# A change to a kernel

A Trainium2 kernel in raw Bass. Each change is traced through the code before it is run; then its result is given, and at the end why.

## The inputs

From the reference program:

~~~python
kernel_name = 'mk_vit_tower_d1_tok_img512_r4_a8257f'
~~~

The reference program's inputs, by name, type and shape:

~~~text
x: float32 [64, 3, 224, 224]
L0_tok_W: float32 [128, 2352]
L0_tok_b: float32 [128]
L0_tok_class_token: float32 [1, 128]
L0_tok_pos_embed: float32 [65, 128]
L0_attn_w_qkv: float32 [384, 128]
L0_attn_w_agg: float32 [128, 128]
L0_attn_b_agg: float32 [128]
L0_ffn_router_w: float32 [128, 4]
L0_ffn_router_b: float32 [4]
L0_ffn_enc_w1: float32 [4, 128, 256]
L0_ffn_enc_b1: float32 [4, 256]
L0_ffn_enc_w2: float32 [4, 256, 256]
L0_ffn_enc_b2: float32 [4, 256]
L0_ffn_enc_g: float32 [4, 256]
L0_ffn_enc_beta: float32 [4, 256]
L0_ffn_attn_in_w: float32 [4, 256, 768]
L0_ffn_attn_in_b: float32 [4, 768]
L0_ffn_attn_out_w: float32 [4, 256, 256]
L0_ffn_attn_out_b: float32 [4, 256]
L0_ffn_lstm_wi_f: float32 [4, 256, 1024]
L0_ffn_lstm_wh_f: float32 [4, 256, 1024]
L0_ffn_lstm_b_f: float32 [4, 1024]
L0_ffn_lstm_wi_b: float32 [4, 256, 1024]
L0_ffn_lstm_wh_b: float32 [4, 256, 1024]
L0_ffn_lstm_b_b: float32 [4, 1024]
L0_ffn_sig_w1: float32 [4, 512, 256]
L0_ffn_sig_b1: float32 [4, 256]
L0_ffn_sig_w2: float32 [4, 256, 256]
L0_ffn_sig_b2: float32 [4, 256]
L0_ffn_tan_w1: float32 [4, 512, 256]
L0_ffn_tan_b1: float32 [4, 256]
L0_ffn_tan_w2: float32 [4, 256, 256]
L0_ffn_tan_b2: float32 [4, 256]
L0_ffn_dec_w1: float32 [4, 256, 256]
L0_ffn_dec_b1: float32 [4, 256]
L0_ffn_dec_w2: float32 [4, 256, 128]
L0_ffn_dec_b2: float32 [4, 128]
L0_ffn_dec_g: float32 [4, 128]
L0_ffn_dec_beta: float32 [4, 128]
~~~

## The kernel

This version passes the check below. Parts that the changes do not touch are left out, as marked.

~~~python
from contextlib import ExitStack
import concourse.bass as bass
from concourse import mybir
F32 = mybir.dt.float32
F16 = mybir.dt.float16
I32 = mybir.dt.int32
ALU = mybir.AluOpType
ACT = mybir.ActivationFunctionType
AX = mybir.AxisListType
ds = bass.ds
P = 128
IMAGES, CHANNELS, GRID, PATCH = 64, 3, 8, 28
ROWS = CHANNELS * PATCH
SIDE = GRID * PATCH
SEQ = GRID * GRID + 1
TOKENS = IMAGES * SEQ
# ... lines 17 to 20 left out
HEAD = 16
EPS = 1e-5
BASE = 4
SCALE = HEAD ** -0.5
GROUP = 4
UNIT = GROUP * SEQ
WIDE = 416
WSTEPS = TOKENS // WIDE
# ... lines 29 to 35 left out
assert WSTEPS * WIDE == TOKENS and (WSTEPS - DEPTH) % RING == 0
def semaphores(nc, ctx, tag=""):
    made = []
    def sem(name):
        made.append(ctx.enter_context(nc.semaphore(tag + name)))
        return made[-1]
    return sem, made
def open_block(nc, ctx, made):
    def clear():
        with nc.Block() as block:
            @block.sync
            def _(sp):
                for s in made:
                    sp.sem_clear(s)
    ctx.callback(clear)
    with nc.Block() as block:
        @block.sync
        def _(sp):
            for s in made:
                sp.sem_inc(s, BASE)
    return ctx.enter_context(nc.Block())
def wide_steps(eng, body):
    for k in range(DEPTH):
        body(k, k % RING, lambda j, k=k: j <= k)
    with eng.Fori(0, (WSTEPS - DEPTH) // RING) as i:
# ... lines 61 to 64 left out
def make_identity(pool, tile, zeroed, done):
    pool.memset(tile[:, :], 0.0).then_inc(zeroed, 1)
    pool.wait_ge(zeroed, BASE + 1)
    pool.affine_select(out=tile[:, :], in_=tile[:, :], compare_op=ALU.not_equal, fill=1.0, base=0,
                       pattern=[[-1, P]], channel_multiplier=1).then_inc(done, 1)
# ... lines 70 to 84 stand in the diff
        cls = sb("cls", [P, 1])
        clsp = sb("clsp", [P, 1])
# ... lines 87 to 121 stand in the diff
            pe.wait_ge(id_done, BASE + 1)
            w_view = w_rows[:, :].rearrange("p (r q) -> p r q", q=PATCH)
            for g in range(turns):
                if g >= 4:
                    pe.wait_ge(kept, BASE + g - 3)
                for j in range(4):
                    m = pe.transpose(ps[0:ROWS, g % 4, j * P:(j + 1) * P], w_view[:, :, 4 * g + j], ident[:, :])
                m.then_inc(turned, 1)
            pe.wait_ge(consts, BASE + 48)
            pe.wait_ge(kept, BASE + turns)
            pe.transpose(ps[:, 0, 0:SEQ], pos_rows[:, :], ident[0:SEQ, 0:SEQ]).then_inc(turned, 1)
# ... lines 133 to 154 stand in the diff
            dve.tensor_tensor(clsp[:, :], cls[:, :], pos[:, 0:1], ALU.mult).then_inc(cls_done, 1)
# ... lines 156 to 169 stand in the diff
        sem, made = semaphores(nc, ctx, tag)
        center = sb("center", [P, P])
        mean = sb("mean", [P, P])
        eps = sb("eps", [P, 1])
# ... lines 174 to 179 left out
        squared, varied, rooted = sem("squared"), sem("varied"), sem("rooted")
        inverted, normed, spilled = sem("inverted"), sem("normed"), sem("spilled")
        block = open_block(nc, ctx, made)
        @block.gpsimd
        def _(pool):
            pool.memset(mean[:, :], 1.0 / P).then_inc(ready, 1)
            pool.memset(eps[:, :], EPS).then_inc(ready, 1)
            pool.memset(center[:, :], -1.0 / P).then_inc(zero, 1)
            pool.wait_ge(zero, BASE + 1)
            pool.affine_select(out=center[:, :], in_=center[:, :], compare_op=ALU.not_equal, fill=1.0 - 1.0 / P,
                               base=0, pattern=[[-1, P]], channel_multiplier=1).then_inc(ready, 1)
            def body(k, slot, live):
                par = slot % 2
                if add is not None and live(0):
                    at = ds(k * WIDE, WIDE)
                    pool.tensor_tensor(src[:, at], src[:, at], add[:, at], ALU.add).then_inc(added, 1)
                if live(2):
                    pool.wait_ge(inverted, BASE + k - 1)
                    pool.tensor_tensor(dst[:, ds((k - 2) * WIDE, WIDE)], xc[:, par, :], rs[:, par, :],
                                       ALU.mult).then_inc(normed, 1)
            wide_steps(pool, body)
        @block.tensor
        def _(pe):
            pe.wait_ge(ready, BASE + 3)
            def body(k, slot, live):
                par = slot % 2
                if live(0):
                    if add is not None:
                        pe.wait_ge(added, BASE + k + 1)
                    if live(2):
                        pe.wait_ge(copied, BASE + k - 1)
                    pe.matmul(ps[:, par, 0:WIDE], center[:, :], src[:, ds(k * WIDE, WIDE)],
                              start=True, stop=True).then_inc(centered, 1)
                if live(1):
                    pe.wait_ge(squared, BASE + k)
                    if live(3):
                        pe.wait_ge(rooted, BASE + k - 2)
                    pe.matmul(ps[:, 3 - par, 0:WIDE], mean[:, :], sq[:, 1 - par, :],
                              start=True, stop=True).then_inc(varied, 1)
            wide_steps(pe, body)
        @block.scalar
        def _(act):
            def body(k, slot, live):
                par = slot % 2
                if live(1):
                    act.wait_ge(varied, BASE + k)
                    if live(3):
                        act.wait_ge(inverted, BASE + k - 2)
                    act.activation(sd[:, 1 - par, :], ps[:, 3 - par, 0:WIDE], ACT.Sqrt,
                                   bias=eps[:, 0:1]).then_inc(rooted, 1)
                if live(0):
                    act.wait_ge(centered, BASE + k + 1)
                    if live(2):
                        act.wait_ge(normed, BASE + k - 1)
                    act.copy(xc[:, par, :], ps[:, par, 0:WIDE]).then_inc(copied, 1)
                    act.wait_ge(copied, BASE + k + 1)
                    act.activation(sq[:, par, :], xc[:, par, :], ACT.Square).then_inc(squared, 1)
            wide_steps(act, body)
        @block.vector
        def _(dve):
            def body(k, slot, live):
                par = slot % 2
                if live(1):
                    dve.wait_ge(rooted, BASE + k)
                    if live(3):
                        dve.wait_ge(normed, BASE + k - 2)
                    dve.reciprocal(rs[:, 1 - par, :], sd[:, 1 - par, :]).then_inc(inverted, 1)
            wide_steps(dve, body)
        if spill:
            @block.sync
            def _(sp):
                sp.wait_ge(normed, BASE + WSTEPS)
                sp.dma_start(spill[0], src[:, :]).then_inc(spilled, 16)
                sp.dma_start(spill[1], dst[:, :]).then_inc(spilled, 16)
                sp.wait_ge(spilled, BASE + 32)
class Attention:
# ... lines 256 to 259 left out
        sb = lambda name, shape, dt=F32: ctx.enter_context(nc.sbuf_tensor(tag + name, shape, dt))
        self.split = split
        self.passes = PASSES if split else ((0, 0),)
        sem = lambda name: make_sem(tag + name)
# ... lines 264 to 293 left out
        self.after = [self.order[s * per:(s + 1) * per] for s in range(self.steps)]
# ... lines 295 to 314 left out
    def pool_run(self, pool, base):
        C, n, NP = self.C, self.steps, self.pieces
        def mask_keys(unit, par, s, start):
            b, c = self.place(s)
            pool.wait_ge(self.piece_kept, BASE + unit * NP + self.index["k", c] + 1)
            pool.wait_ge(self.scored, BASE + unit * n + (0 if start else s - 1))
            if s < C:
                pool.tensor_tensor(
                    self.qc[:, s % 2],
                    self.q[:, par, c, 0:UNIT:SEQ].unsqueeze(2).broadcast_to([P, GROUP, self.CLS]),
                    self.mask[:, :].unsqueeze(1).broadcast_to([P, GROUP, self.CLS]), ALU.mult).then_inc(self.class_masked, 1)
            pool.tensor_tensor(
                self.km[:, s % 2],
                self.k[:, par, c, b * SEQ:(b + 1) * SEQ].unsqueeze(1).broadcast_to([P, self.NH, SEQ]),
                self.mask[:, 0:self.NH].unsqueeze(2).broadcast_to([P, self.NH, SEQ]), ALU.mult).then_inc(self.keys_masked, 1)
        def norm(unit, s):
            pool.wait_ge(self.inverted, BASE + unit * n + s)
            v, k = (s - 1) % 4, self.slots(s - 1)
            pool.tensor_tensor(self.p[:, v, 0:k], self.p[:, v, 0:k],
                               self.ri[:, v, 0:k].unsqueeze(2).broadcast_to([P, k, SEQ]),
                               ALU.mult).then_inc(self.normed, 1)
# ... lines 336 to 346 left out
    def pe_piece(self, pe, ps, w_in, unit, par, idx):
        C = self.C
# ... lines 349 to 360 left out
    def pe_run(self, pe, base, ps, w_in, w_out, ident):
        C, n, NP = self.C, self.steps, self.pieces
        def behind(unit, par, s, first, pieces):
# ... lines 364 to 374 left out
            if s >= self.WEIGH or not first:
# ... lines 376 to 381 left out
                pe.wait_ge(self.piece_kept, BASE + (unit if own else unit - 1) * NP + self.index["v", b] + 1)
# ... lines 383 to 392 left out
        def unit_(unit, at, par, first, last):
            issued = 0
            for s in range(n):
                b, c = self.place(s)
                g = unit * n + s
                pe.wait_ge(self.piece_kept, BASE + unit * NP + self.index["q", c] + 1)
# ... lines 399 to 459 left out
    def dve_run(self, dve, base, ps, src, extra=None):
        n = self.steps
        def take(unit, at, par, before):
            dve.wait_ge(self.piece_done, BASE + before * self.pieces)
            now = src[:, :, ds(at * UNIT, UNIT)]
# ... lines 465 to 505 left out
    def act_piece(self, act, ps, bias_q, factor, unit, par, idx):
        C = self.C
# ... lines 508 to 510 left out
        if kind == "v":
            dst = self.v[:, par * GROUP + m, :, 0:4:3, :]
            now = bank[0:SEQ, 0:C * P].rearrange("p (j a d) -> p j a d", a=2, d=HEAD)
# ... lines 514 to 522 left out
    def act_run(self, act, base, ps, bias_q, bias_o, store_o, factor=1.0):
# ... lines 524 to 569 left out
def first_attention_stage(nc, ps, io, z, out, ident):
    with ExitStack() as ctx:
        sb = lambda name, shape: ctx.enter_context(nc.sbuf_tensor(name, shape, F32))
        sem, made = semaphores(nc, ctx)
        att = Attention(nc, ctx, sem, "a1_", 1)
        rows = sb("a1_rows", [P, 4, HID])
        cols = sb("a1_cols", [P, 4, P])
        bias = sb("a1_bias", [P, 1])
        loaded, turned, kept = sem("a1_loaded"), sem("a1_w_turned"), sem("a1_w_kept")
        block = open_block(nc, ctx, made)
        w_in, w_out = cols[:, 0:3, :].rearrange("p a b -> p (a b)").unsqueeze(1).unsqueeze(1), cols[:, 3:4, :]
        @block.sync
        def _(sp):
            sp.dma_start(rows[:, 0:3, :], io["w_qkv"].rearrange("(a p) d -> p a d", p=P)).then_inc(loaded, 16)
            sp.dma_start(rows[:, 3, :], io["w_agg"]).then_inc(loaded, 16)
            sp.dma_start(bias[:, :], io["b_agg"].rearrange("(p a) -> p a", a=1)).then_inc(loaded, 16)
        @block.gpsimd
        def _(pool):
            att.pool_setup(pool)
            att.pool_run(pool, 0)
        @block.tensor
        def _(pe):
            pe.wait_ge(loaded, BASE + 48)
            for a in range(4):
                m = pe.transpose(ps[:, 0, a * P:(a + 1) * P], rows[:, a, :], ident[:, :])
            m.then_inc(turned, 1)
            pe.wait_ge(kept, BASE + 1)
            att.pe_run(pe, 0, ps, w_in, w_out, ident)
        @block.vector
        def _(dve):
            dve.wait_ge(turned, BASE + 1)
            dve.tensor_copy(cols[:, :, :], ps[:, 0, :].rearrange("p (a m) -> p a m", a=4)).then_inc(kept, 1)
            att.dve_run(dve, 0, ps, z[:, :].unsqueeze(1))
        @block.scalar
        def _(act):
            def store(at, m, bank, b):
                return act.activation(out[:, ds(at * UNIT, UNIT)], bank, ACT.Identity, bias=b)
            act.wait_ge(att.v_zeroed, BASE + 1)
            act.wait_ge(loaded, BASE + 48)
            att.act_run(act, 0, ps, None, bias, store)
def front(nc, ps, io, h1_dram, z2_dram):
    with ExitStack() as ctx:
        sb = lambda name, shape: ctx.enter_context(nc.sbuf_tensor(name, shape, F32))
# ... lines 613 to 622 left out
def experts_stage(nc, ps, io, z2_dram, x_dram, peak_dram):
    with ExitStack() as ctx:
        sb = lambda name, shape: ctx.enter_context(nc.sbuf_tensor(name, shape, F32))
        sem, made = semaphores(nc, ctx)
# ... lines 627 to 657 left out
        h1 = sb("x_h1", [P, 2, KD, WIDE])
# ... lines 659 to 668 left out
        consts, z_in, id_zero, id_done, ones = (sem("x_consts"), sem("x_z_in"), sem("x_id_zero"), sem("x_id_done"),
# ... lines 670 to 674 left out
        squared, varied, rooted, inverted, h_ready = (sem("x_squared"), sem("x_varied"), sem("x_rooted"),
                                                      sem("x_inverted"), sem("x_h_ready"))
        saved = sem("x_saved")
        block = open_block(nc, ctx, made)
# ... lines 679 to 681 left out
        def _(sp):
            def load(e):
                sp.dma_start(raw_w1[:, :], io["enc_w1"][ds(e, 1)].rearrange("a k n -> (a k) n")).then_inc(raw_loaded, 16)
                for raw, name in ((raw_w2, "enc_w2"), (raw_in, "attn_in_w"), (raw_out, "attn_out_w")):
                    sp.dma_start(raw[:, :, :], io[name][ds(e, 1)].rearrange("a (k p) n -> p (a k) n", p=P)).then_inc(raw_loaded, 16)
            def save(e):
                sp.wait_ge(att.out_kept, BASE + (e + 1) * att.UNITS * KD)
                sp.dma_start(x_dram[ds(e, 1)].rearrange("a t f k b -> f (a t) (k b)"),
                             xo[:, :, :, :].rearrange("p t k b -> p t (k b)")).then_inc(saved, 16)
            load(0)
            sp.dma_start(z[:, :], z2_dram).then_inc(z_in, 16)
            with sp.Fori(0, EXPERTS - 1) as e:
                sp.wait_ge(w_low, BASE + e + 1)
                load(e + 1)
                save(e)
            save(EXPERTS - 1)
            sp.wait_ge(peaked, BASE + EXPERTS * att.UNITS)
            sp.dma_start(peak_dram, peak[:, :]).then_inc(saved, 16)
            sp.wait_ge(saved, BASE + 16 * (EXPERTS + 1))
        @block.gpsimd
        def _(pool):
            make_identity(pool, ident, id_zero, id_done)
            pool.memset(mean[:, :], 1.0 / D).then_inc(ones, 1)
            pool.memset(eps[:, :], EPS).then_inc(ones, 1)
            pool.memset(units[:, :], 1.0).then_inc(ones, 1)
            pool.wait_ge(id_done, BASE + 1)
            pool.wait_ge(ones, BASE + 3)
            att.pool_setup(pool)
            with pool.Fori(0, EXPERTS) as e:
                def body(k, slot, live):
                    par = slot % 2
                    if live(2):
                        pool.wait_ge(inverted, BASE + e * STEPS + k - 1)
                        pool.tensor_tensor(h[:, :, ds((k - 2) * WIDE, WIDE)], hc[:, (slot - 2) % RING],
                                           rs[:, par, :].unsqueeze(1).broadcast_to([P, KD, WIDE]),
                                           ALU.mult).then_inc(h_ready, 1)
                wide_steps(pool, body)
                att.pool_run(pool, e * att.UNITS)
        @block.tensor
        def _(pe):
# ... lines 722 to 776 left out
        def _(dve):
# ... lines 778 to 851 left out
        def _(act):
# ... lines 853 to 857 left out
            with act.Fori(0, EXPERTS) as e:
                act.wait_ge(prepared, BASE + e + 1)
                at = VECTORS["b1"][0]
                def body(k, slot, live):
                    par = slot % 2
                    at_ = e * STEPS + k
                    if live(0):
                        for m in range(KD):
# ... lines 866 to 868 left out
                            act.activation(h1[:, par, m, :], ps[:, m, 0:WIDE], ACT.Relu,
                                           bias=vec[:, at + m:at + m + 1]).then_inc(h1_kept, 1)
# ... lines 871 to 884 left out
                def store(at, m, bank, b):
                    dst = xo[:, :, m, ds(at * GROUP, GROUP)].rearrange("p t b -> p b t")
                    return act.activation(dst, bank.rearrange("p (b t) -> p b t", t=SEQ), ACT.Identity, bias=b)
                act.wait_ge(att.v_zeroed, BASE + 1)
                att.act_run(act, e * att.UNITS, ps, in_b, out_b, store, factor[:, 0:1])
def lstm_stage(nc, ps, io, x_dram, peak_dram, mem_dram):
# ... lines 891 to 893 left out
    TRIPS = (SEQ - 1) // 2
# ... lines 895 to 898 left out
    with ExitStack() as ctx:
        sb = lambda name, shape, dt=F32: ctx.enter_context(nc.sbuf_tensor(name, shape, dt))
        sem, made = semaphores(nc, ctx)
# ... lines 902 to 905 left out
        bias = sb("l_bias", [P, EXPERTS, G4])
# ... lines 907 to 926 left out
        bias_in, peak_in, id_zero, id_done, ones_done = [
# ... lines 928 to 932 left out
        summed, biased, gated, ig_done, fc_done, cell_done, squashed, h_done, turned, h_high, h_low = [
# ... lines 934 to 936 left out
        block = open_block(nc, ctx, made)
# ... lines 938 to 940 left out
        def load_x(sp, t, split):
            sp.wait_ge(x_low, BASE + split)
            for d in range(2):
                pos = t if d == 0 else SEQ - 1 - t
                src = x_dram[:, ds(pos, 1)].rearrange("e a f k b -> f (e a) (k b)")
                sp.dma_start(x[:, d].rearrange("p e k b -> p e (k b)"), src).then_inc(x_in, 16)
        def save_h(sp, t, e):
            sp.wait_ge(h_low, BASE + t * EXPERTS + e + 1)
            for d in range(2):
                pos = t if d == 0 else SEQ - 1 - t
# ... lines 951 to 953 left out
        def _(sp):
# ... lines 955 to 990 left out
        def _(pool):
            make_identity(pool, ident, id_zero, id_done)
            pool.wait_ge(id_done, BASE + 1)
            pool.memset(ones[:, :], 1.0).then_inc(ones_done, 1)
            for q in range(MATRICES):
                e, d, j = q // 4, q // 2 % 2, q % 2
                part = w[:, e, d, KD * j:KD * (j + 1)]
                pool.wait_ge(w_high, BASE + q + 1)
                pool.tensor_tensor(part[:, :, 1, :], stage[q % STAGES][:, :, :], part[:, :, 0, :],
                                   ALU.subtract).then_inc(w_low, 1)
        @block.tensor
        def _(pe):
            def products(t, e, first):
# ... lines 1004 to 1019 left out
                mm.then_inc(summed, 1)
            def turn(t, e):
                v = t * EXPERTS + e
                for x in (e, e + 1):
# ... lines 1024 to 1026 left out
                    mm.then_inc(turned, 1)
            PAR = lambda t, first: 0 if first else parity[0]
            parity = [0]
            pe.wait_ge(id_done, BASE + 1)
# ... lines 1031 to 1054 left out
        def _(dve):
            def low_x(t, par, e):
                dve.wait_ge(x_high, BASE + t * EXPERTS + e + 1)
                dve.scalar_tensor_tensor(out=xs[:, par, 1, :, e], in0=x[:, :, e], scalar=x_scale[:, e:e + 1],
                                         in1=xs[:, par, 0, :, e], op0=ALU.mult, op1=ALU.subtract).then_inc(x_low, 1)
# ... lines 1060 to 1066 left out
            dve.wait_ge(id_done, BASE + 1)
            for g in range(GROUPS):
                e, d = g // 2, g % 2
                rows = slice(d * HALF, (d + 1) * HALF)
                dve.tensor_reduce(most[:, g, 0:1], peak[:, e, :], AX.X, ALU.max).then_inc(measured, 1)
# ... lines 1072 to 1101 left out
            def update(t, e, first, par, last):
                v, z = t * EXPERTS + e, e % 2
                gz = gates[:, z, :]
                dve.wait_ge(summed, BASE + v + 1)
                if not first or e >= 2:
                    dve.wait_ge(h_done, BASE + v - 1)
                dve.scalar_tensor_tensor(
                    out=gz.rearrange("p (n c) -> p n c", n=2), in0=ps[:, 2 * z:2 * z + 2, :], scalar=unscale[:, e:e + 1],
                    in1=bias[:, e, :].rearrange("p (n c) -> p n c", n=2), op0=ALU.mult, op1=ALU.add).then_inc(biased, 1)
# ... lines 1111 to 1116 left out
                dve.wait_ge(gated, BASE + (v + 1) * 2)
                if first:
                    dve.tensor_tensor(cell[:, e, :], gz[:, 0:D], gz[:, 3 * D:4 * D], ALU.mult).then_inc(cell_done, 1)
                else:
                    dve.tensor_tensor(ig[:, :], gz[:, 0:D], gz[:, 3 * D:4 * D], ALU.mult).then_inc(ig_done, 1)
                    dve.tensor_tensor(cell[:, e, :], gz[:, D:2 * D], cell[:, e, :], ALU.mult).then_inc(fc_done, 1)
                    dve.wait_ge(ig_done, BASE + v - EXPERTS + 1)
                    dve.wait_ge(fc_done, BASE + v - EXPERTS + 1)
                    dve.tensor_tensor(cell[:, e, :], cell[:, e, :], ig[:, :], ALU.add).then_inc(cell_done, 1)
                dve.wait_ge(squashed, BASE + v + 1)
                if not first:
                    dve.wait_ge(turned, BASE + v - 3)
                dve.tensor_tensor(hid[:, e, :], gz[:, 2 * D:3 * D], tc[:, :], ALU.mult).then_inc(h_done, 1)
# ... lines 1130 to 1144 left out
        def _(act):
# ... lines 1146 to 1148 left out
            def keep_h(v, e, t):
                act.wait_ge(turned, BASE + v + 1)
# ... lines 1151 to 1153 left out
            def squash(t, e, par, last):
                v, z = t * EXPERTS + e, e % 2
                act.wait_ge(biased, BASE + v + 1)
                act.activation(gates[:, z, 0:3 * D], gates[:, z, 0:3 * D], ACT.Sigmoid).then_inc(gated, 1)
                act.activation(gates[:, z, 3 * D:4 * D], gates[:, z, 3 * D:4 * D], ACT.Tanh).then_inc(gated, 1)
# ... lines 1159 to 1164 left out
            for q in range(MATRICES):
# ... lines 1166 to 1170 left out
                act.copy(w[:, e, d, KD * j:KD * (j + 1), 0, :], stage[q % STAGES][:, :, :]).then_inc(w_high, 1)
# ... lines 1172 to 1189 left out
            with act.Fori(0, TRIPS - 1) as i:
                trip(i, False)
            trip(TRIPS - 1, True)
            keep_h(SEQ * EXPERTS - 2, EXPERTS - 2, SEQ - 1)
            keep_h(SEQ * EXPERTS - 1, EXPERTS - 1, SEQ - 1)
HEAD_VECTORS = dict(sig_b1=(0, KD), sig_b2=(2, KD), tan_b1=(4, KD), tan_b2=(6, KD), dec_b1=(8, KD), dec_b2=(10, 1),
                    dec_g=(11, 1), dec_beta=(12, 1))
NHEAD = 13
def head_stage(nc, ps, io, h1_dram, z2_dram, mem_dram, out):
    TC = 5
    W = TC * IMAGES
    CHUNKS = SEQ // TC
    with ExitStack() as ctx:
        sb = lambda name, shape, dt=F32: ctx.enter_context(nc.sbuf_tensor(name, shape, dt))
# ... lines 1204 to 1210 stand in the diff
            at += k * width
        raw = sb("h_raw", [P, 2, at])
        w = sb("h_w", [P, EXPERTS, 2, at], F16)
        OURS = PLACE["s2"][0]
# ... lines 1215 to 1232 left out
        rwb = sb("h_rwb", [P, EXPERTS, P])
# ... lines 1234 to 1236 left out
        mem = sb("h_mem", [P, 2, 2, TC, 2, KD, IMAGES], F16)
        rs1 = sb("h_rs1", [P, KD, W])
        rt1 = sb("h_rt1", [P, KD, W])
        rs1s, rt1s, ggs, rd1s = [sb(n, [P, 2, KD, W], F16) for n in ("h_rs1s", "h_rt1s", "h_ggs", "h_rd1s")]
        gs = sb("h_gs", [P, KD, W])
        gt = sb("h_gt", [P, KD, W])
        gg = sb("h_gg", [P, KD, W])
        rd1 = sb("h_rd1", [P, KD, W])
        dc = sb("h_dc", [P, EXPERTS, W])
        sq = sb("h_sq", [P, W])
        var = sb("h_var", [P, EXPERTS, W])
        y = sb("h_y", [P, EXPERTS, W])
        PAIRS_OUT = -(-TC // 2)
        acc = sb("h_acc", [P, PAIRS_OUT * P])
        logit = sb("h_logit", [P, EXPERTS, W])
        lg = sb("h_lg", [P, EXPERTS, W])
        lmax = sb("h_lmax", [P, W])
        lsum = sb("h_lsum", [P, W])
# ... lines 1255 to 1266 stand in the diff
                                    "w_low", "w_low2")]
        mem_in = [sem(f"h_mem_in{q}") for q in range(2)]
        out_done, vec_turned, vec_kept = sem("h_out_done"), sem("h_vec_turned"), sem("h_vec_kept")
        block = open_block(nc, ctx, made)
# ... lines 1271 to 1274 left out
        tiles = lambda a: a.rearrange("p (t b) -> p t b", b=IMAGES)
        major = lambda a: a.rearrange("p (b s) -> p s b", s=SEQ)
        @block.sync
        def _(sp):
            for name, (at, k) in HEAD_VECTORS.items():
                sp.dma_start(vec_rows[E * at:E * (at + k), :],
                             io[name].rearrange("e (k p) -> (e k) p", p=P)).then_inc(v_in, 16)
            sp.dma_start(rw[:, :], io["router_w"]).then_inc(v_in, 16)
            sp.dma_start(rb[:, :], io["router_b"].partition_broadcast(P)).then_inc(v_in, 16)
            def load_mem(c, e):
                for d in range(2):
                    sp.dma_start(mem[:, e % 2, d].rearrange("p t q k b -> p t (q k b)"),
                                 mem_dram[e, d][ds(c * TC, TC)].rearrange("t f q k b -> f t (q k b)")).then_inc(mem_in[e % 2], 16)
            NAMES = dict(s1="sig_w1", t1="tan_w1", d1="dec_w1", s2="sig_w2", t2="tan_w2", d2="dec_w2")
            for e in range(E):
                if e >= 2:
                    sp.wait_ge(w_low, BASE + e - 1)
                    sp.wait_ge(w_low2, BASE + e - 1)
                for name, (at, k, width) in PLACE.items():
                    sp.dma_start(raw[:, e % 2, at:at + k * width].rearrange("p (k n) -> p k n", n=width),
                                 io[NAMES[name]][e].rearrange("(k p) n -> p k n", p=P)).then_inc(raw_in[e % 2], 16)
# ... lines 1296 to 1302 stand in the diff
                load_mem(0, e)
            with sp.Fori(0, CHUNKS - 1) as i:
                for e in range(E):
                    sp.wait_ge(S["t1_done"], BASE + ((i + 1) * E + e - 1) * KD)
                    load_mem(i + 1, e)
        @block.gpsimd
        def _(pool):
            make_identity(pool, ident, id_zero, id_done)
            pool.memset(mean[:, :], 1.0 / P).then_inc(ones, 1)
            pool.memset(eps[:, :], EPS).then_inc(ones, 1)
            pool.memset(units[:, :], 1.0).then_inc(ones, 1)
            pool.memset(acc[:, :], 0.0).then_inc(ones, 1)
# ... lines 1315 to 1320 stand in the diff
                pool.wait_ge(S[name + "_high"], BASE + n + 1)
                pool.tensor_tensor(split[:, 1], scaled[:, :, :], split[:, 0], ALU.subtract).then_inc(S[name + "_split"], 1)
            def mix(c, e):
                n = c * (E - 1) + e
                if e == 1:
                    pool.wait_ge(S["turned"], BASE + c)
# ... lines 1327 to 1329 left out
                pool.tensor_tensor(acc[:, 0:W], y[:, 0, :] if e == 1 else acc[:, 0:W], y[:, e, :],
                                   ALU.add).then_inc(S["stepped"], 1)
            def finish(c):
                pool.wait_ge(S["stepped"], BASE + (c + 1) * (E - 1))
                pool.wait_ge(S["linverted"], BASE + c + 1)
                pool.tensor_tensor(acc[:, 0:W], acc[:, 0:W], linv[:, :], ALU.mult).then_inc(S["divided"], 1)
                pool.wait_ge(S["divided"], BASE + c + 1)
                pool.tensor_tensor(tiles(acc[:, 0:W]), tiles(acc[:, 0:W]), major(h1[:, :])[:, ds(c * TC, TC), :],
                                   ALU.add).then_inc(S["mixed"], 1)
            def chunk(c, first):
# ... lines 1340 to 1353 left out
            chunk(0, True)
            pool.wait_ge(h1_in, BASE + 16)
            with pool.Fori(0, CHUNKS - 1) as i:
                chunk(i + 1, False)
# ... lines 1358 to 1362 left out
        def _(pe):
            pe.wait_ge(ones, BASE + 3)
            pe.wait_ge(v_in, BASE + 16 * (len(HEAD_VECTORS) + 2))
            pe.wait_ge(id_done, BASE + 1)
# ... lines 1367 to 1369 left out
            for e in range(E):
                at, _ = HEAD_VECTORS["dec_b2"]
# ... lines 1372 to 1382 left out
            pe.wait_ge(id_done, BASE + 1)
            def group(name, e, banks, moving):
                at, nk, width = PLACE[name]
                for m, bank in enumerate(banks):
                    for k in range(nk):
                        for turn_, (a, b) in enumerate(PASSES):
                            here = at + k * width + m * P
                            mm = pe.matmul(ps[:, bank, 0:W], w[:, e, b, here:here + P], moving(k, a),
# ... lines 1391 to 1393 left out
            def decode(p, e, step):
# ... lines 1395 to 1400 left out
                else:
                    pe.wait_ge(S["squared"], BASE + p + 1)
                    pe.matmul(ps[:, 7, 0:W], mean[:, :], sq[:, :], start=True, stop=True).then_inc(S["var_done"], 1)
            def chunk(c, first):
                for e in range(E):
# ... lines 1406 to 1412 left out
                    if prev:
                        pe.wait_ge(S["logits_kept"], BASE + n)
                        pe.wait_ge(S["var_kept"], BASE + n - 1)
# ... lines 1416 to 1422 left out
                    pe.wait_ge(S["s1_split"], BASE + n + 1)
                    pe.wait_ge(S["t2_kept"], BASE + n * KD)
                    group("s2", e, (4, 5), part_of(rs1s))
                    if prev:
# ... lines 1427 to 1434 stand in the diff
                    group("t2", e, (4, 5), part_of(rt1s))
                if not first:
                    turn_out(c - 1, c * E + E - 1)
            def turn_out(c, variances):
                pe.wait_ge(S["mixed"], BASE + c + 1)
                pe.wait_ge(S["var_kept"], BASE + variances)
                for j in range(PAIRS_OUT):
                    mm = pe.transpose(ps[:, 7, j * P:(j + 1) * P], acc[:, j * P:(j + 1) * P], ident[:, :])
                mm.then_inc(S["turned"], 1)
            chunk(0, True)
            with pe.Fori(0, CHUNKS - 1) as i:
                chunk(i + 1, False)
            LAST = CHUNKS * E - 1
            pe.wait_ge(S["logits_kept"], BASE + LAST + 1)
            pe.wait_ge(S["var_kept"], BASE + LAST)
# ... lines 1450 to 1453 left out
        @block.vector
        def _(dve):
# ... lines 1456 to 1460 left out
            dve.tensor_copy(rwb[:, :, :], rw[:, :].unsqueeze(2).broadcast_to([P, E, P])).then_inc(prep, 1)
            dve.wait_ge(prep_pe, BASE + 1)
            at, _ = HEAD_VECTORS["dec_b2"]
            dve.tensor_tensor(b2c[:, :], vec[:, :, at], ps[:, 0, 0:E], ALU.subtract).then_inc(prep, 1)
            dve.wait_ge(vec_kept, BASE + len(HEAD_VECTORS))
            dve.wait_ge(id_done, BASE + 1)
# ... lines 1467 to 1470 left out
            for e in range(E):
                here = raw[:, e % 2]
                dve.wait_ge(raw_in[e % 2], BASE + (e // 2 + 1) * 16 * NW)
                at, k, width = PLACE["d2"]
                d2 = here[:, at:at + k * width].rearrange("p (k n) -> p k n", n=width)
                dve.tensor_reduce(d2_sum[:, :], d2, AX.X, ALU.add).then_inc(centred, 1)
                dve.wait_ge(centred, BASE + 3 * e + 1)
                dve.tensor_scalar(d2_mean[:, :], d2_sum[:, :], 1.0 / P, None, ALU.mult).then_inc(centred, 1)
                dve.wait_ge(centred, BASE + 3 * e + 2)
                dve.tensor_tensor(d2, d2, d2_mean[:, :].unsqueeze(2).broadcast_to([P, k, width]), ALU.subtract).then_inc(centred, 1)
                dve.wait_ge(centred, BASE + 3 * e + 3)
                for n, (at, k, width) in enumerate(PLACE.values()):
                    dve.tensor_reduce(most[:, e, n:n + 1], here[:, at:at + k * width], AX.X, ALU.max, apply_absolute_value=True)
                for n, name in enumerate(HIDDEN):
                    at, k = HEAD_VECTORS[name]
                    op = dve.tensor_reduce(most[:, e, NW + n:NW + n + 1], vec[:, e, at:at + k], AX.X, ALU.max,
# ... lines 1487 to 1495 left out
                then(dve.tensor_reduce(row_most[:, :], ps[0:NW + 3, 2, 0:P], AX.X, ALU.max))
                then(dve.tensor_scalar(diag[:, :], ident[0:NW + 3, 0:NW + 3], row_most[:, 0:1], None, ALU.mult), after=False)
                dve.wait_ge(most_shared, BASE + e + 1)
                then(dve.tensor_scalar(bound[:, 0:NW], ps[:, 3, 0:NW], TINY, None, ALU.max))
                then(dve.scalar_tensor_tensor(out=bound[:, NW:NW + 3], in0=bound[:, 0:3], scalar=2.0 * D, in1=ps[:, 3, NW:NW + 3],
                                              op0=ALU.mult, op1=ALU.add))
                then(dve.tensor_scalar(power[:, :].bitcast(I32), bound[:, :].bitcast(I32), EXPONENT, None, ALU.bitwise_and))
                then(dve.reciprocal(inv_power[:, :], power[:, :]))
                then(dve.tensor_scalar(w_scale[:, e, :], inv_power[:, 0:NW], TOP, None, ALU.mult), after=False)
                then(dve.tensor_scalar(r_scale[:, :], inv_power[:, NW:NW + 3], TOP, None, ALU.mult), after=False)
                then(dve.scalar_tensor_tensor(out=factor[:, e, 0:3], in0=power[:, 0:3], scalar=1.0 / TOP,
                                              in1=inv_power[:, NW:NW + 3], op0=ALU.mult, op1=ALU.mult), after=False)
                then(dve.scalar_tensor_tensor(out=factor[:, e, 3:NW], in0=power[:, 3:NW], scalar=1.0 / TOP / TOP,
                                              in1=SECOND(power), op0=ALU.mult, op1=ALU.mult))
                for n, name in enumerate(HIDDEN):
                    at, k = HEAD_VECTORS[name]
                    then(dve.tensor_scalar(bias1[:, e, n, :], vec[:, e, at:at + k], r_scale[:, n:n + 1], None, ALU.mult), after=False)
                assert step[0] == SIZING * (e + 1)
                if e:
                    low_w(e - 1)
            low_w(E - 1)
            def high(name, n, scaled, split, readers):
# ... lines 1518 to 1533 stand in the diff
                dve.reciprocal(linv[:, :], lsum[:, :]).then_inc(S["linverted"], 1)
            def scale(c, e):
                n = c * E + e
                dve.wait_ge(S["rooted"], BASE + c + 1)
# ... lines 1538 to 1540 left out
                at, _ = HEAD_VECTORS["dec_g"]
                dve.scalar_tensor_tensor(out=y[:, e, :], in0=dc[:, e, :], scalar=vec[:, e, at:at + 1],
                                         in1=var[:, e, :], op0=ALU.mult, op1=ALU.mult).then_inc(S["normed"], 1)
                dve.wait_ge(S["normed"], BASE + n + 1)
                dve.scalar_tensor_tensor(out=y[:, e, :], in0=y[:, e, :], scalar=vec[:, e, at + 1:at + 2],
                                         in1=lg[:, e, :], op0=ALU.add, op1=ALU.mult).then_inc(S["scaled"], 1)
            def keep_d2(p, e):
                dve.wait_ge(S["d2_done"], BASE + p + 1)
                dve.tensor_scalar(dc[:, e, :], ps[:, 6, 0:W], factor[:, e, 5:6], b2c[:, e:e + 1],
                                  ALU.mult, ALU.add).then_inc(S["d2_kept"], 1)
            def keep_var(p, e):
                dve.wait_ge(S["var_done"], BASE + p + 1)
                dve.tensor_copy(var[:, e, :], ps[:, 7, 0:W]).then_inc(S["var_kept"], 1)
            def chunk(c, first):
                for e in range(E):
# ... lines 1556 to 1571 left out
                    dve.wait_ge(S["logits"], BASE + n + 1)
                    dve.tensor_scalar(logit[:, e, :], ps[:, 6, 0:W], rb[:, e:e + 1], None,
                                      ALU.add).then_inc(S["logits_kept"], 1)
                    dve.wait_ge(S["t2_kept"], BASE + (n + 1) * KD)
                    dve.wait_ge(S["g_split"], BASE + n)
                    dve.scalar_tensor_tensor(out=gg[:, :, :], in0=gs[:, :, :], scalar=TOP, in1=gt[:, :, :],
                                             op0=ALU.mult, op1=ALU.mult).then_inc(S["gated"], 1)
                    dve.wait_ge(S["gated"], BASE + n + 1)
# ... lines 1580 to 1601 left out
        def _(act):
# ... lines 1603 to 1612 left out
            def column(e, name):
                at, _ = HEAD_VECTORS[name]
                return lambda m: vec[:, e, at + m:at + m + 1]
            def exponentials(c):
                act.wait_ge(S["lshifted"], BASE + c + 1)
                act.activation(lg[:, :, :], lg[:, :, :], ACT.Exp).then_inc(S["lexped"], 1)
            def square(p, e):
                act.wait_ge(S["d2_kept"], BASE + p + 1)
                act.wait_ge(S["var_done"], BASE + p)
                act.activation(sq[:, :], dc[:, e, :], ACT.Square).then_inc(S["squared"], 1)
            def roots(c):
                act.wait_ge(S["var_kept"], BASE + (c + 1) * E)
                act.activation(var[:, :, :], var[:, :, :], ACT.Sqrt, bias=eps[:, 0:1]).then_inc(S["rooted"], 1)
            def rows_out(c):
                act.wait_ge(S["turned"], BASE + c + 1)
                act.wait_ge(out_done, BASE + c * 32)
                act.copy(rows[:, :, :], ps[:, 7, 0:PAIRS_OUT * P].rearrange("p (j f) -> p j f", f=P)).then_inc(S["rows_kept"], 1)
                act.wait_ge(S["rows_kept"], BASE + c + 1)
                here = out[:, ds(c * TC, TC), :]
                for odd in range(2):
                    act.dma_start(here[:, odd:TC:2, :],
                                  rows[odd * IMAGES:(odd + 1) * IMAGES, 0:(TC + 1 - odd) // 2, :]).then_inc(out_done, 16)
            def chunk(c, first):
                for e in range(E):
# ... lines 1637 to 1645 left out
                    act.wait_ge(S["gated"], BASE + n)
# ... lines 1647 to 1654 left out
            for e in range(E):
# ... lines 1656 to 1660 left out
                act.copy(w[:, e, 0, :], raw[:, e % 2, :]).then_inc(w_high, 1)
# ... lines 1662 to 1670 left out
def vit_tower(nc, inputs, out):
    first = dict(x="x", tok_W="L0_tok_W", tok_b="L0_tok_b", cls="L0_tok_class_token", pos="L0_tok_pos_embed",
                 w_qkv="L0_attn_w_qkv", w_agg="L0_attn_w_agg", b_agg="L0_attn_b_agg")
    experts = {name[len("L0_ffn_"):]: ap for name, ap in inputs.items() if name.startswith("L0_ffn_")}
    scratch = lambda name, *shape: nc.dram_tensor(name, shape, F32).ap()
    h1 = scratch("h1_scratch", P, TOKENS)
    z2 = scratch("z2_scratch", P, TOKENS)
# ... lines 1678 to 1709 left out
~~~

## The check

Each version is built for the chip and then run in the instruction-level simulator with its race detector on. The run must end, and the outputs must be finite and agree with the reference within bounds. A version can fail by a data race, a semaphore race, a deadlock, NaN or inf, wrong values, a read of memory that it has not written, or a refusal by the build. The simulator fills memory that was never written with NaN and refuses most reads of bytes that still belong to an earlier tile.

## Change 1, to the kernel above

~~~diff
--- before.py
+++ after.py
@@ -70,15 +70,19 @@
 def tokens_stage(nc, ps, io, h0, ident):
     XI = 4
     SLOTS = 2
-    PADDED = 96
     TRIPS = IMAGES // XI // SLOTS
     NP = GRID * GRID
+    WHOLE = 21
+    SPLIT = ((0, 32), (32, 64), (64, ROWS))
+    HIGH = 96
+    assert WHOLE == len(SPLIT) * (PATCH - WHOLE)
     with ExitStack() as ctx:
         sb = lambda name, shape: ctx.enter_context(nc.sbuf_tensor(name, shape, F32))
         sem, made = semaphores(nc, ctx)
-        image = sb("image", [PADDED, SLOTS, XI, GRID, SIDE])
+        image = sb("image", [ROWS, SLOTS, XI, GRID, SIDE])
+        packed = sb("packed", [P, SLOTS, WHOLE, XI * NP])
         w_rows = sb("w_rows", [P, ROWS * PATCH])
-        w_cols = sb("w_cols", [PADDED, PATCH, P])
+        w_cols = sb("w_cols", [P, WHOLE, P])
         pos_rows = sb("pos_rows", [SEQ, P])
         pos = sb("pos", [P, SEQ])
         bias = sb("tok_bias", [P, 1])
@@ -87,35 +91,41 @@
         loaded = [sem(f"image_loaded{i}") for i in range(SLOTS)]
         consts, w_in = sem("consts_loaded"), sem("w_loaded")
         id_zero, id_done = sem("id_zeroed"), sem("id_done")
-        turned, kept = sem("w_turned"), sem("w_kept")
-        padded = sem("rows_padded")
+        turned, kept, padded = sem("w_turned"), sem("w_kept"), sem("rows_padded")
+        packed_act, packed_dve = sem("packed_by_act"), sem("packed_by_dve")
         summed, stored, cls_done = sem("tok_summed"), sem("tok_stored"), sem("cls_done")
         block = open_block(nc, ctx, made)
         turns = PATCH // 4
+        def whole(s):
+            return (packed[0:ROWS, s].rearrange("p q (r j) -> p q r j", j=GRID),
+                    image[:, s].rearrange("p b g (j q) -> p q (b g) j", q=PATCH)[:, 0:WHOLE])
+        def part(s, k):
+            lo, hi = SPLIT[k]
+            return (packed[HIGH:HIGH + hi - lo, s, k:WHOLE:len(SPLIT)].rearrange("p q (r j) -> p q r j", j=GRID),
+                    image[lo:hi, s].rearrange("p b g (j q) -> p q (b g) j", q=PATCH)[:, WHOLE:PATCH])
         @block.sync
         def _(sp):
             sp.dma_start(w_rows[:, :], io["tok_W"]).then_inc(w_in, 16)
             sp.dma_start(pos_rows[:, :], io["pos"]).then_inc(consts, 16)
             sp.dma_start(bias[:, :], io["tok_b"].rearrange("(p a) -> p a", a=1)).then_inc(consts, 16)
             sp.dma_start(cls[:, :], io["cls"].rearrange("a p -> p a")).then_inc(consts, 16)
-            def load(chunk, s, first=False):
+            def load(chunk, s):
                 for c in range(CHANNELS):
-                    if first and c == CHANNELS - 1:
-                        sp.wait_ge(padded, BASE + 3)
                     for b in range(XI):
                         src = io["x"][ds(chunk * XI + b, 1), c].rearrange("a (g p) w -> p (a g) w", p=PATCH)
                         sp.dma_start(image[c * PATCH:(c + 1) * PATCH, s, b], src).then_inc(loaded[s], 16)
             for s in range(SLOTS):
-                load(s, s, s == 0)
+                load(s, s)
             with sp.Fori(0, TRIPS - 1) as i:
                 for s in range(SLOTS):
-                    sp.wait_ge(summed, BASE + i * SLOTS + s + 1)
+                    sp.wait_ge(packed_act, BASE + i * SLOTS + s + 1)
+                    sp.wait_ge(packed_dve, BASE + i * SLOTS + s + 1)
                     load((i + 1) * SLOTS + s, s)
         @block.gpsimd
         def _(pool):
             make_identity(pool, ident, id_zero, id_done)
             pool.wait_ge(id_done, BASE + 1)
-            pool.memset(image[64:PADDED, 1], 0.0).then_inc(padded, 1)
+            pool.memset(packed[64:P, 1], 0.0).then_inc(padded, 1)
         @block.tensor
         def _(pe):
             pe.wait_ge(w_in, BASE + 16)
@@ -133,22 +143,40 @@
             pe.wait_ge(kept, BASE + turns + 1)
             with pe.Fori(0, TRIPS) as i:
                 for s in range(SLOTS):
-                    pe.wait_ge(loaded[s], BASE + (i + 1) * 16 * CHANNELS * XI)
-                    pe.wait_ge(stored, BASE + i * SLOTS)
-                    cols = image[:, s].rearrange("p b g (j q) -> p b g j q", q=PATCH)
-                    for q in range(PATCH):
-                        m = pe.matmul(ps[:, s % 2, 0:XI * NP], w_cols[:, q, :], cols[:, :, :, :, q],
-                                      start=(q == 0), stop=(q == PATCH - 1))
+                    pe.wait_ge(packed_act, BASE + i * SLOTS + s + 1)
+                    pe.wait_ge(packed_dve, BASE + i * SLOTS + s + 1)
+                    pe.wait_ge(stored, BASE + i * SLOTS + s - 1)
+                    for q in range(WHOLE):
+                        m = pe.matmul(ps[:, s, 0:XI * NP], w_cols[:, q, :], packed[:, s, q, :],
+                                      start=(q == 0), stop=(q == WHOLE - 1))
                     m.then_inc(summed, 1)
+        @block.scalar
+        def _(act):
+            act.wait_ge(padded, BASE + 3)
+            with act.Fori(0, TRIPS) as i:
+                for s in range(SLOTS):
+                    act.wait_ge(loaded[s], BASE + (i + 1) * 16 * CHANNELS * XI)
+                    act.wait_ge(summed, BASE + i * SLOTS + s - 1)
+                    for k in range(2):
+                        to, of = part(s, k)
+                        op = act.copy(to, of)
+                    op.then_inc(packed_act, 1)
         @block.vector
         def _(dve):
-            dve.memset(image[64:PADDED, 0], 0.0).then_inc(padded, 1)
-            dve.memset(w_cols[64:PADDED], 0.0).then_inc(padded, 1)
+            dve.memset(packed[64:P, 0], 0.0).then_inc(padded, 1)
+            dve.memset(w_cols[64:P], 0.0).then_inc(padded, 1)
             dve.wait_ge(padded, BASE + 3)
             for g in range(turns):
                 dve.wait_ge(turned, BASE + g + 1)
-                dve.tensor_copy(w_cols[0:ROWS, 4 * g:4 * g + 4, :],
-                                ps[0:ROWS, g % 4, :].rearrange("p (j m) -> p j m", j=4)).then_inc(kept, 1)
+                now = ps[0:ROWS, g % 4, :].rearrange("p (j m) -> p j m", j=4)
+                here = min(max(WHOLE - 4 * g, 0), 4)
+                if here:
+                    op = dve.tensor_copy(w_cols[0:ROWS, 4 * g:4 * g + here, :], now[:, 0:here, :])
+                for k, (lo, hi) in enumerate(SPLIT if here < 4 else ()):
+                    at = len(SPLIT) * (4 * g + here - WHOLE) + k
+                    op = dve.tensor_copy(w_cols[HIGH:HIGH + hi - lo, at:at + len(SPLIT) * (3 - here) + 1:len(SPLIT), :],
+                                         now[lo:hi, here:4, :])
+                op.then_inc(kept, 1)
             dve.wait_ge(turned, BASE + turns + 1)
             dve.tensor_copy(pos[:, :], ps[:, 0, 0:SEQ]).then_inc(kept, 1)
             dve.wait_ge(kept, BASE + turns + 1)
@@ -156,14 +184,29 @@
             dve.wait_ge(cls_done, BASE + 1)
             h0_view = h0[:, :].rearrange("p (b s) -> p b s", s=SEQ)
             dve.tensor_copy(h0_view[:, :, 0], clsp[:, :].broadcast_to([P, IMAGES])).then_inc(cls_done, 1)
-            with dve.Fori(0, TRIPS) as i:
-                for s in range(SLOTS):
-                    dve.wait_ge(summed, BASE + i * SLOTS + s + 1)
-                    out = h0[:, ds((i * SLOTS + s) * XI * SEQ, XI * SEQ)].rearrange("p (b s) -> p b s", s=SEQ)
-                    dve.scalar_tensor_tensor(
-                        out=out[:, :, 1:SEQ], in0=ps[:, s % 2, 0:XI * NP].rearrange("p (b t) -> p b t", t=NP),
-                        scalar=bias[:, 0:1], in1=pos[:, 1:SEQ].unsqueeze(1).broadcast_to([P, XI, NP]),
-                        op0=ALU.add, op1=ALU.mult).then_inc(stored, 1)
+            def pack(i, s):
+                dve.wait_ge(loaded[s], BASE + (i + 1) * 16 * CHANNELS * XI)
+                dve.wait_ge(summed, BASE + i * SLOTS + s - 1)
+                to, of = whole(s)
+                dve.tensor_copy(to, of)
+                to, of = part(s, 2)
+                dve.tensor_copy(to, of).then_inc(packed_dve, 1)
+            def store(i, s):
+                dve.wait_ge(summed, BASE + i * SLOTS + s + 1)
+                out = h0[:, ds((i * SLOTS + s) * XI * SEQ, XI * SEQ)].rearrange("p (b s) -> p b s", s=SEQ)
+                dve.scalar_tensor_tensor(
+                    out=out[:, :, 1:SEQ], in0=ps[:, s, 0:XI * NP].rearrange("p (b t) -> p b t", t=NP),
+                    scalar=bias[:, 0:1], in1=pos[:, 1:SEQ].unsqueeze(1).broadcast_to([P, XI, NP]),
+                    op0=ALU.add, op1=ALU.mult).then_inc(stored, 1)
+            pack(0, 0)
+            pack(0, 1)
+            store(0, 0)
+            with dve.Fori(0, TRIPS - 1) as i:
+                pack(i + 1, 0)
+                store(i, 1)
+                pack(i + 1, 1)
+                store(i + 1, 0)
+            store(TRIPS - 1, 1)
 def norm_stage(nc, ps, tag, src, dst, add, spill):
     with ExitStack() as ctx:
         sb = lambda name, shape: ctx.enter_context(nc.sbuf_tensor(tag + name, shape, F32))
@@ -1204,7 +1247,7 @@
         sem, made = semaphores(nc, ctx)
         ident = sb("h_ident", [P, P])
         h1 = sb("h_h1", [P, TOKENS])
-        z2 = sb("h_z2", [P, TOKENS])
+        z2s = sb("h_z2s", [P, SEQ, IMAGES])
         PLACE, at = {}, 0
         for name, k, width in (("s1", 2 * KD, D), ("t1", 2 * KD, D), ("d1", KD, D), ("s2", KD, D), ("t2", KD, D), ("d2", KD, P)):
             PLACE[name] = (at, k, width)
@@ -1255,12 +1298,13 @@
         linv = sb("h_linv", [P, W])
         rows = sb("h_rows", [P, PAIRS_OUT, P])
         names = ("s1_done s1_kept t1_done t1_kept s2_done s2_kept t2_done t2_kept d1_done d1_kept d2_done d2_kept "
-                 "squared var_done var_kept gated logits logits_kept lmaxed lshifted lexped lsummed linverted "
+                 "squared var_done var_kept gated logits logits_kept paired lmaxed lshifted lexped lsummed linverted "
                  "s1_high t1_high d1_high g_high s1_split t1_split d1_split g_split "
                  "rooted inverted normed scaled stepped divided mixed turned rows_kept")
         S = {n: sem("h_" + n) for n in names.split()}
         v_in, z2_in, h1_in, id_zero, id_done, ones, prep, prep_pe = [
             sem("h_" + n) for n in ("v_in", "z2_in", "h1_in", "id_zero", "id_done", "ones", "prep", "prep_pe")]
+        z2_sorted = sem("h_z2_sorted")
         raw_in = [sem(f"h_raw_in{q}") for q in range(2)]
         centred, measured, most_turned, most_shared, sizing, w_scaled, w_high, w_low, w_low2 = [
             sem("h_" + n) for n in ("centred", "measured", "most_turned", "most_shared", "sizing", "w_scaled", "w_high",
@@ -1296,7 +1340,8 @@
                 if e == 1:
                     load_mem(0, 0)
                     load_mem(0, 1)
-                    sp.dma_start(z2[:, :], z2_dram).then_inc(z2_in, 16)
+                    sp.dma_start(h1[:, :], z2_dram).then_inc(z2_in, 16)
+            sp.wait_ge(z2_sorted, BASE + 1)
             sp.dma_start(h1[:, :], h1_dram).then_inc(h1_in, 16)
             for e in range(2, E):
                 sp.wait_ge(S["t1_done"], BASE + (e - 1) * KD)
@@ -1315,6 +1360,9 @@
             pool.wait_ge(ones, BASE + 4)
             pool.wait_ge(id_done, BASE + 1)
             for e in range(E):
+                if e == 2:
+                    pool.wait_ge(z2_in, BASE + 16)
+                    pool.tensor_copy(z2s[:, :, :], major(h1[:, :])).then_inc(z2_sorted, 1)
                 pool.wait_ge(w_high, BASE + e + 1)
                 pool.tensor_tensor(w[:, e, 1, 0:OURS], raw[:, e % 2, 0:OURS], w[:, e, 0, 0:OURS], ALU.subtract).then_inc(w_low, 1)
             def low(name, n, scaled, split):
@@ -1427,8 +1475,8 @@
                         decode(n - 1, before, 2)
                         pe.wait_ge(S["d2_kept"], BASE + n)
                     if first and e == 0:
-                        pe.wait_ge(z2_in, BASE + 16)
-                    pe.matmul(ps[:, 6, 0:W], rwb[:, e, :], major(z2[:, :])[:, ds(c * TC, TC), :],
+                        pe.wait_ge(z2_sorted, BASE + 1)
+                    pe.matmul(ps[:, 6, 0:W], rwb[:, e, :], z2s[:, ds(c * TC, TC), :],
                               start=True, stop=True).then_inc(S["logits"], 1)
                     pe.wait_ge(S["t1_split"], BASE + n + 1)
                     pe.wait_ge(S["s2_kept"], BASE + (n + 1) * KD)
@@ -1518,16 +1566,20 @@
                 dve.wait_ge(S[name + "_kept"], BASE + (n + 1) * KD)
                 dve.wait_ge(S[readers], BASE + n * (KD if readers != "d2_done" else 1))
                 dve.tensor_copy(split[:, 0], scaled[:, :, :]).then_inc(S[name + "_high"], 1)
-            over = lambda a: a[:, :, :].rearrange("p e w -> p w e")
             all_ = lambda a: a[:, :].unsqueeze(1).broadcast_to([P, E, W])
             def shift_logits(c):
                 dve.wait_ge(S["logits_kept"], BASE + (c + 1) * E)
-                dve.tensor_reduce(lmax[:, :], over(logit), AX.X, ALU.max).then_inc(S["lmaxed"], 1)
+                dve.tensor_tensor(lg[:, 0:2, :], logit[:, 0:2, :], logit[:, 2:4, :], ALU.max).then_inc(S["paired"], 1)
+                dve.wait_ge(S["paired"], BASE + 2 * c + 1)
+                dve.tensor_tensor(lmax[:, :], lg[:, 0, :], lg[:, 1, :], ALU.max).then_inc(S["lmaxed"], 1)
                 dve.wait_ge(S["lmaxed"], BASE + c + 1)
                 dve.tensor_tensor(lg[:, :, :], logit[:, :, :], all_(lmax), ALU.subtract).then_inc(S["lshifted"], 1)
             def sum_up(c):
                 dve.wait_ge(S["lexped"], BASE + c + 1)
-                dve.tensor_reduce(lsum[:, :], over(lg), AX.X, ALU.add).then_inc(S["lsummed"], 1)
+                dve.tensor_tensor(lsum[:, :], lg[:, 0, :], lg[:, 1, :], ALU.add)
+                dve.tensor_tensor(lmax[:, :], lg[:, 2, :], lg[:, 3, :], ALU.add).then_inc(S["paired"], 1)
+                dve.wait_ge(S["paired"], BASE + 2 * c + 2)
+                dve.tensor_tensor(lsum[:, :], lsum[:, :], lmax[:, :], ALU.add).then_inc(S["lsummed"], 1)
             def invert_sum(c):
                 dve.wait_ge(S["lsummed"], BASE + c + 1)
                 dve.wait_ge(S["mixed"], BASE + c)
~~~

### Trace

1. The hunks in order.
 - tokens_stage allocations: `image` drops to 84 partitions, `packed` [128,2,21,256] is new, `w_cols` becomes [128,21,128].
 - Semaphores `packed_act`, `packed_dve`, and views `whole` and `part`.
 - sync: the `padded` wait goes; reloads wait on the two packed counts instead of `summed`.
 - gpsimd: the memset moves to `packed[64:P, 1]`.
 - tensor: 21 matmuls over `packed`, bank `s`, with a looser `stored` wait.
 - scalar: a new block that packs parts 0 and 1.
 - vector: memsets, split `w_cols` copies, and `pack`/`store` pipelined.
 - head: `z2` becomes `z2s` [128,65,64]; semaphores `paired` and `z2_sorted`; z2 is staged in `h1`; a pool copy; the PE reads `z2s`; max and sum become pairwise tensor_tensor ops using `lg`, `lmax`, `lsum`.

2. Packing arithmetic. 28 columns q, 84 rows. Columns 0..20 go whole to partitions 0..83, slot q. Columns 21..27 are cut into rows 0..31, 32..63, 64..83 and placed from partition 96 in slots 3(q-21)+k. `k:WHOLE:len(SPLIT)` gives 0,3,..,18; 1,..,19; 2,..,20: seven slots each. The source `[:, WHOLE:PATCH]` also has seven columns, so both sides are [32,7,32,8] (20 partitions for k=2). Column order is (b g) j, i.e. b*64+g*8+j, the token order `store` reads.

3. Do the weights land in matching slots? For g=0..4, here=4 and there are no splits. For g=5, here=min(21-20,4)=1: slot 20 is written whole, and at=3*(20+1-21)+k=k with slice k:k+7:3, slots k,k+3,k+6 for q=21,22,23, from `now[lo:hi, 1:4]`. For g=6, here=0: at=9+k, slice of length 10, four slots 9+k..18+k for q=24..27. The largest is 20, inside 21. The weights agree with step 2 slot for slot.

4. Is every byte the 128-row matmul reads written? The memsets cover rows 64..127 of `w_cols` and both `packed` slots. Rows 84..95 keep zero; rows 116..127 keep zero in the k=2 slots. Rows 0..63 are written by `whole` and the weight copies. All three memsets raise `padded`; DVE and ACT both wait BASE+3 before writing over them, so no memset follows a copy. The PE waits `kept` turns+1 plus both packed counts.

5. Are unincremented copies covered? `op.then_inc(kept, 1)` is on the last of up to four copies, `packed_act` on the second ACT copy, `packed_dve` on the second DVE copy. The Trainium skill's PSUM page states that the ScalarE and VectorE queues are strict FIFO, so the last increment stands for the earlier copies. ACT writes partitions 96..127 in slots 0 and 1 mod 3; DVE writes 0..83 and 96..115 in slots 2 mod 3. The byte sets are disjoint, though interleaved.

6. Are the operands legal? Starts are 0, 32, 64 and 96, with at most 32 partitions from 32 and from 96 and at most 64 from 64. The copies have one input each, so input and output may start in different quadrants: the skill's hang rule needs two SBUF inputs. PSUM reads are by DVE only, and free dims number three. GpSimd touches SBUF only.

7. Counts, n=2i+s. ACT and DVE pack n wait `loaded[s]` at BASE+192(i+1) (12 DMAs of 16) and `summed` at BASE+n-1. For n=0 that is 3, already met; for n=2 it is one finished sum, the previous user of slot 0; for n=15 it is 14, so n=13 is done. The sync reload waits both packed counts at n+1, so neither reader still holds `image[s]`, and the next group on `loaded[s]` starts only after the full count was consumed. The PE at n waits `stored` BASE+n-1: bank s was last used at n-2 and its store is number n-1. The weaker wait is exact.

8. Can the pipeline deadlock? DVE order: pack 0, pack 1, store 0; trip i: pack 2i+2 (needs sum 2i), store 2i+1, pack 2i+3 (needs sum 2i+1), store 2i+2. At i=0, pack 2 needs sum 0, already consumed by store 0. Store 1 needs PE n=1, with both packs ready and `stored` at BASE+0. Store 2 needs PE n=2: pack 2 on both engines and stored count 1. At i=6, store 14 needs pack 14, just done; final store 15 needs pack 15, done in that trip. Loads for the next trip depend only on packs. No cycle appears.

9. h1 as a staging place. Sync at e=1 issues z2 into `h1`; pool at e=2 waits `z2_in` BASE+16, copies to `z2s`, raises `z2_sorted`; sync waits that before the h1 DMA overwrites it. Does sync block before z2 is issued? Its waits begin at e=2, needing w_low 1, which pool raises at e=0 before the copy. Sync at e=3 needs w_low 2, from pool e=1. The pool then continues to e=2 and 3. The first PE logits matmul waits `z2_sorted`; the pool's later use of `h1` waits `h1_in`, which comes after it. All sizes equal the old `z2`.

10. Softmax. E=4, as `turned, BASE + v - 3` implies. Max: pairs (0,2),(1,3) go into `lg[:,0:2]`, `paired` 2c+1 is awaited, then lmax, `lmaxed`, then the subtract overwrites lg. Could the earlier write to lg hurt a reader? The readers printed are DVE's own `scale` and `sum_up` and ACT's Exp, whose completion `sum_up` awaited; the write moves up past the `lmaxed` wait but stays behind the wait on `logits_kept`, which DVE itself raises, so DVE's reads ahead of that increment are complete. The calling order is in left-out lines, but the subtract in the same function already overwrote all of lg.

11. Sum: lsum=lg0+lg1, lmax=lg2+lg3 with `paired` 2c+2, wait, then the in-place add with `lsummed`. The FIFO puts the lsum write before the awaited increment, closing the read-after-write. lmax's old reader, the subtract, completed before Exp could run. `paired` has one producer and two increments per chunk: c=0 gives 1,2; c=12 gives 25,26. That closes.

12. Space: tokens_stage gains 43008-3584=39424 bytes to about 119 KiB of its own; the caller's tensors are left out, so no total is formed. The head's size is unchanged.

13. Nothing found fails. The riskiest access is the interleaved ACT/DVE write of `packed[96:]`, closed by the disjoint slots modulo 3 and by both packed waits in front of the PE. A pass is forecast, the remaining doubt being the unseen space total and call order.

Verdict before the run: it passes the check (chance of passing: 88 in 100).

### Result

The version passed the check. It also gave the right result on a Trainium2 chip.

## Why change 1 passed

A near version failed with a data race:

~~~text
RaceCondition: Serialization hazard (Pool instruction with Q7 core 4 writing SBUF partitions 64-79 then Pool instruction with Q7 core 0 writing SBUF partitions 64-79): the earlier instruction is Pool instruction #7 and engine Pool is only synchronized with Pool instructions through #5 when the current instruction issues; two Q7 cores both reading, or both writing, the same 16 SBUF partitions at the same time can corrupt data and hang the Pool engine (seen on trn2 hardware). Make the Pool engine wait for the earlier instruction's completion before it issues the current one.
Earlier instruction:
[cut]
~~~

From that version to this one:

~~~diff
--- before.py
+++ after.py
@@ -125,4 +125,5 @@
         def _(pool):
             make_identity(pool, ident, id_zero, id_done)
+            pool.wait_ge(id_done, BASE + 1)
             pool.memset(packed[64:P, 1], 0.0).then_inc(padded, 1)
         @block.tensor
~~~

The place where it could most easily have broken is the Pool block of `tokens_stage`. `make_identity` ends with an `affine_select` that writes `ident` from partition 0, so core 4 writes partitions 64-79. The next Pool compute instruction is `pool.memset(packed[64:P, 1], 0.0)`. It starts at partition 64, so core 0 writes 64-79. The two write different tensors, but different cores are on the same 16 partitions.

The line that keeps this right is `pool.wait_ge(id_done, BASE + 1)`: `id_done` is raised by the `affine_select` itself. The starting kernel has the same wait in front of its memset of `image[64:PADDED, 1]`; the change alters the memset and keeps the wait.

The near version differs only by that line. Its message names core 4 writing 64-79, then core 0 writing 64-79, with Pool synchronized only through #5 and the earlier instruction being #7. The later part is cut, but the `affine_select` is the only Pool compute instruction between the awaited memset of `ident` and the memset of `packed`, and the added wait is on the semaphore that it raises, so it is #7.

The GPSIMD page of the Trainium skill supports it: consecutive Pool instructions are not a barrier between cores. The rest holds by the waits that the trace follows, among them those on `packed_act`, `packed_dve`, `padded`, `summed`, `stored`, `paired` and `z2_sorted`.

The trace in hindsight. The forecast was right. Steps 4, 5 and 7 carried it: the padding rows, the packed slots and the reload counts recount correctly (12 DMAs of 16 make 192), as does step 12's 43008-3584=39424.

One gap remains: no step looks at the Pool neighbours of the moved memset. Step 6 closes with "GpSimd touches SBUF only", and the wait on `id_done`, which the near version shows to be decisive, is never quoted.

Steps 10 and 12 rested partly on left-out lines, the calling order in the head and the caller's tensors. The passing result settles both doubts for this kernel: it built, and the check found no race.

To carry over. When a change retargets a Pool write that starts at a partition other than 0, find the Pool instruction before it and check for a wait on that instruction's completion, because the cores are counted from each operand's start partition and disjoint tensors do not remove the hazard.
